# A change to a kernel

A Trainium2 kernel in raw Bass. Each change is traced through the code before it is run; then its result is given, and at the end why.

## The inputs

The reference program's inputs, by name, type and shape:

~~~text
L0_attn_x: float32 [4, 1024, 128]
L0_attn_qkv_w: float32 [128, 384]
L0_attn_qkv_b: float32 [384]
L0_attn_out_w: float32 [128, 128]
L0_attn_out_b: float32 [128]
L0_ffn_router_w: float32 [8, 128]
L0_ffn_rg: float32 [8, 128, 512]
L0_ffn_ru: float32 [8, 128, 512]
L0_ffn_rd: float32 [8, 512, 128]
L0_ffn_sg: float32 [128, 1024]
L0_ffn_su: float32 [128, 1024]
L0_ffn_sd: float32 [1024, 128]
L1_attn_ln_gamma: float32 [128]
L1_attn_ln_beta: float32 [128]
L1_attn_Wq: float32 [128, 128]
L1_attn_bq: float32 [128]
L1_attn_Wk: float32 [128, 128]
L1_attn_bk: float32 [128]
L1_attn_Wv: float32 [128, 128]
L1_attn_bv: float32 [128]
L1_attn_Wo: float32 [128, 128]
L1_attn_bo: float32 [128]
L1_attn_mu: float32 [1, 1, 1, 1]
L1_ffn_wqkv: float32 [2, 128, 1536]
L1_ffn_q_scale: float32 [2, 64]
L1_ffn_k_scale: float32 [2, 64]
L1_ffn_wo: float32 [2, 512, 128]
L1_ffn_ln_g: float32 [2, 128]
L1_ffn_ln_b: float32 [2, 128]
L1_ffn_w1: float32 [2, 128, 682]
L1_ffn_b1: float32 [2, 682]
L1_ffn_w2: float32 [2, 341, 128]
L1_ffn_b2: float32 [2, 128]
L2_attn_g: float32 [1]
L2_attn_uv_w: float32 [640, 128]
L2_attn_gamma: float32 [2, 128]
L2_attn_beta: float32 [2, 128]
L2_attn_w_rel: float32 [255]
L2_attn_o_w: float32 [128, 256]
L2_attn_res_scale: float32 [128]
L2_ffn_router_w: float32 [8, 128]
L2_ffn_wg: float32 [8, 128, 512]
L2_ffn_wu: float32 [8, 128, 512]
L2_ffn_wd: float32 [8, 512, 128]
L3_attn_Wq: float32 [128, 128]
L3_attn_Wk: float32 [128, 128]
L3_attn_Wv: float32 [128, 128]
L3_attn_Wb: float32 [16, 128]
L3_attn_Wo: float32 [128, 128]
L3_attn_conv_q: float32 [128, 4]
L3_attn_conv_k: float32 [128, 4]
L3_attn_conv_v: float32 [128, 4]
L3_attn_o_norm_w: float32 [8]
L3_ffn_W1: float32 [128, 512]
L3_ffn_b1: float32 [512]
L3_ffn_quantum_phases: float32 [512]
L3_ffn_quantum_weights_real: float32 [512]
L3_ffn_quantum_weights_imag: float32 [512]
L3_ffn_W2: float32 [512, 128]
L3_ffn_b2: float32 [128]
~~~

## The kernel

This version passes the check below. Parts that the changes do not touch are left out, as marked.

~~~python
from contextlib import ExitStack
import numpy as np
import concourse.bass as bass
from concourse import mybir
F32 = mybir.dt.float32
BF16 = mybir.dt.bfloat16
I32 = mybir.dt.int32
ALU = mybir.AluOpType
ACT = mybir.ActivationFunctionType
AX = mybir.AxisListType.X
NT = 4096
NC = 32
NB = 4
T = 1024
# ... lines 15 to 21 left out
    def up(self, key=None, by=1):
        self.n += by
        self.at[key] = self.n
        return self.sem, by
class Rehearsal:
    def then_inc(self, sem, by):
        return self
# ... lines 29 to 36 left out
    def wait_ge(self, signal, key=LAST):
        if key is LAST:
            count = signal.n
        else:
            count = signal.at[key] if self.real else signal.at.get(key, 0)
        if self.met.get(signal, 0) < count:
            self.met[signal] = count
            if self.real:
                self.op.wait_ge(signal.sem, count)
class Banks:
    def __init__(self):
        self.of, self.until = {}, {}
    def take(self, e, bank, key, *until):
        for signal, event in self.until.get(bank, ()):
            e.wait_ge(signal, event)
        self.until[bank] = until
        self.of[key] = bank
        return bank
class Ring:
    def __init__(self, *banks):
        self.b, self.i = banks, 0
    def next(self):
        b = self.b[self.i % len(self.b)]
        self.i += 1
        return b
# ... lines 62 to 65 left out
    def sig(self, name):
        if name not in self.signals:
            self.signals[name] = Signal(self.ctx.enter_context(self.nc.semaphore(name)))
        return self.signals[name]
    def sb(self, shape, dt=F32, c=None):
        self.n += 1
        return (c or self.ctx).enter_context(self.nc.sbuf_tensor(f"t{self.n}", shape, dt))
# ... lines 73 to 75 left out
    def stage(self, pe=None, act=None, dve=None, pool=None, sp=None, keep=()):
# ... lines 77 to 108 left out
def program(nc, a, out):
    ctx = ExitStack()
    with ctx:
        core = Core(nc, ctx)
        sb, dram, stage, sig = core.sb, core.dram, core.stage, core.sig
        PS = ctx.enter_context(nc.psum_tensor("PS", [128, 8, 512], F32))
        PM, PV, SC = sig("pe_products"), sig("pe_weighted"), sig("pe_scores")
        AC, PW = sig("act_done"), sig("act_weights")
        DV, DG = sig("dve_done"), sig("dve_gated")
        PO = sig("pool_done")
        LD = sig("loaded")
        X = sb([128, NC, 128])
        ident = sb([128, 128])
        XN = sb([128, NC, 128])
        XT = sb([128, NT])
        stats = sb([128, NC, 6])
# ... lines 125 to 127 left out
        ring_s = sb([128, 128])
        def take(e, bank, key, *until):
            return core.banks.take(e, bank, key, *until)
        def bank(key):
            return core.banks.of[key]
        def bc3(v, n=NC, f=128):
            return v.unsqueeze(1).broadcast_to([128, n, f])
        def rows4(b):
            return PS[:, b, :].rearrange("p (c f) -> p c f", c=4)
        def chunk4(t, j):
            return t[:, 4 * j:4 * j + 4, :]
# ... lines 139 to 163 left out
        def turn_pe(e, src, tag, ring, wait, evac, n=NC):
# ... lines 165 to 180 left out
        def turn_dve_scaled(e, dst, tag, scale, bias, n=NC):
# ... lines 182 to 189 left out
        def norm_stage(src, dst, eps, tag, turned=None, load=None, scale=None, bias=None, counted=False,
                       pool=None, also_sp=None):
            def sp(e):
                load(e)
            def pe(e):
                if load:
                    e.wait_ge(LD, "x")
                def wait(j):
                    e.wait_ge(DV, (tag, 4 * j + 2))
                    e.wait_ge(AC, (tag, 4 * j + 3))
                turn_pe(e, dst, tag, Ring(*range(8)), wait, only_dve if scale is not None else alternate)
            def act(e):
                norm_act(e, src, dst, tag)
                if turned is not None and scale is None:
                    turn_act(e, turned, tag)
            def dve(e):
                if load:
                    e.wait_ge(LD, "x")
                norm_dve(e, src, dst, eps, tag, counted)
                if turned is None:
                    return
                if scale is None:
                    turn_dve(e, turned, tag)
                else:
                    turn_dve_scaled(e, turned, tag, scale, bias)
            stage(pe=pe if turned is not None else None, act=act, dve=dve, sp=sp if load else also_sp,
                  pool=pool)
        def attention(first, wq, wk, wv, bq, bk, bvb, wo, extra, load, row, mix=None, also=None):
            with ExitStack() as c:
# ... lines 219 to 261 left out
                PVB, MISC = 6, 7
# ... lines 263 to 549 left out
                    def then():
                        e.wait_ge(DV)
                        return e.op
# ... lines 553 to 691 left out
                            e.op.tensor_tensor(xo, rows4(bank((what, *i))), xo, ALU.add).then_inc(*DV.up(("proj", b, j)))
# ... lines 693 to 696 left out
                    def then():
                        e.wait_ge(PO)
                        return e.op
# ... lines 700 to 712 left out
                            e.op.tensor_tensor(X[:], X[:], bc3(row[:]), ALU.add).then_inc(*PO.up("bias"))
# ... lines 714 to 800 left out
        RT, GZ, SH = sig("route_in"), sig("zeros_out"), sig("shared_in")
# ... lines 802 to 909 left out
                def then():
                    e.wait_ge(DV)
                    return e.op
# ... lines 913 to 1078 left out
                    def order():
                        for x in range(3):
                            yield "fetch", x
                        yield "flip", 0
                        for x in range(8):
                            if x < 7:
                                yield "flip", x + 1
                            yield "up", x
                            if x:
                                yield "down", x - 1
                            if x + 3 < 8:
                                yield "fetch", x + 3
                        yield "down", 7
# ... lines 1092 to 1182 left out
                def order():
                    yield "route", 0, 0
                    for j in range(8):
                        for f in range(nf):
                            yield "up", j, f
                            i = nf * j + f
                            if i % 2 and i < 24:
                                yield ("sums" if i in (7, 11) else "route"), j, f
                        if j:
                            yield "down", j - 1, 0
                    yield "down", 7, 0
# ... lines 1194 to 1219 left out
                def act(e):
                    mix.route_act(e)
                    for what, j, f in order():
                        if what == "up":
                            i = nf * j + f
                            e.wait_ge(PM, ("g", j, f))
                            if i > 3:
                                e.wait_ge(DV, ((i - 4) // nf, (i - 4) % nf))
                            e.op.activation(SG[i % 4][:], PS[:, bank(("g", j, f)), :], ACT.Silu).then_inc(
                                *AC.up((j, f)))
                def dve(e):
                    steps = mix.route_dve(e)
                    for what, j, f in order():
                        if what == "route":
                            next(steps, None)
                        elif what == "up":
                            e.wait_ge(PM, ("u", j, f))
                            e.wait_ge(AC, (j, f))
                            if j > 1:
                                e.wait_ge(PM, ("d", j - 2))
                            e.op.tensor_tensor(H[j % 2][:, f, :], SG[(nf * j + f) % 4][:],
                                               PS[:, bank(("u", j, f)), :], ALU.mult).then_inc(*DV.up((j, f)))
                        elif what == "down":
                            e.wait_ge(PM, ("d", j))
                            xo = chunk4(X, j)
                            e.op.tensor_tensor(xo, rows4(bank(("d", j))), xo, ALU.add).then_inc(*DV.up(("x", j)))
# ... lines 1246 to 1253 left out
                def pe(e):
                    def wait(j):
                        e.wait_ge(DV, ("xa", 4 * j + 2))
                        e.wait_ge(AC, ("xa", 4 * j + 3))
                    turn_pe(e, XA, "xa", Ring(*range(8)), wait, only_dve)
                def act(e):
                    e.wait_ge(DV, "var")
                    e.op.activation(rs[:], rs[:], ACT.Sqrt).then_inc(*AC.up("root"))
                    e.wait_ge(DV, "var2")
                    e.op.activation(r2[:], r2[:], ACT.Sqrt).then_inc(*AC.up("root2"))
                    e.wait_ge(DV, "nm2")
                    for ch in range(1, NC, 2):
                        e.op.activation(XA[:, ch, :], X[:, ch, :], ACT.Identity, bias=n2[:, ch:ch + 1],
                                        scale=r2[:, ch:ch + 1]).then_inc(*AC.up(("xa", ch)))
                def dve(e):
                    def then():
                        e.wait_ge(DV)
                        return e.op
# ... lines 1272 to 1306 left out
        def local_layers(ahead):
# ... lines 1308 to 1312 left out
            with ExitStack() as c0:
# ... lines 1314 to 1569 left out
                            def then():
                                e.wait_ge(DV)
                                return e.op
# ... lines 1573 to 1682 left out
                def local_ffn(l):
                    with ExitStack() as c:
# ... lines 1685 to 1704 left out
                        def sp(e):
                            e.op.dma_start(wqkv[:], a["L1_ffn_wqkv"][1]).then_inc(*W1.up("w", 16))
                            load_wo(e, 1)
# ... lines 1708 to 1739 left out
                        def act(e):
# ... lines 1741 to 1744 left out
                            for what, j, k in order():
# ... lines 1746 to 1755 left out
                                elif what == "up":
# ... lines 1757 to 1760 left out
                                    e.op.activation(SG[k][0:n, :], PS[0:n, bank(("g", j, k)), :], ACT.Gelu,
                                                    bias=b1[0:n, 3 + k:4 + k]).then_inc(*AC.up((j, k)))
# ... lines 1763 to 1820 left out
                                e.op.tensor_tensor(to, to, bc3(b2[:], 4), ALU.add).then_inc(*PO.up(("rest", j)))
# ... lines 1822 to 1825 left out
        def layer_two():
            sc = 128.0 ** -0.5
            with ExitStack() as c:
# ... lines 1829 to 1840 left out
                with ExitStack() as c1:
                    XS = sb([128, NC, 128], c=c1)
                    sv, cc = sb([128, NC], c=c1), sb([128, NC], c=c1)
                    def sp(e):
                        e.op.dma_start(gg[:], a["L2_attn_g"].unsqueeze(0).broadcast_to([128, 1])).then_inc(
                            *LD.up("g", 16))
                        mix.consts(e)
                        for t, src in ((w, a["L2w"]), (gam, a["L2g"]), (rope, a["rope2"].rearrange("k p t -> p k t")),
                                       (w254, a["L2_attn_w_rel"][254:255].unsqueeze(0).broadcast_to([128, 1])),
                                       (wr, a["L2r2"]), (ow, a["L2o"]),
                                       (res, a["L2_attn_res_scale"].unsqueeze(0).broadcast_to([128, 128]))):
                            e.op.dma_start(t[:], src).then_inc(*GC.up("w", 16))
                    def pe(e):
                        ring = Ring(*range(8))
                        def rows(tag):
                            def wait(j):
                                e.wait_ge(DV, (tag, 4 * j + 2))
                                e.wait_ge(AC, (tag, 4 * j + 3))
                            return wait
                        turn_pe(e, XN, "xn", ring, rows("xn"), alternate)
                        turn_pe(e, XS, "xs", ring, rows("xs"), alternate)
                    def act(e):
                        e.wait_ge(DV, "var")
                        e.op.activation(rs[:], rs[:], ACT.Sqrt).then_inc(*AC.up("root"))
                        e.op.activation(sv[:], mv[:, :, 1], ACT.Sqrt).then_inc(*AC.up("spread"))
                        e.wait_ge(DV, "nm")
                        for ch in range(1, NC, 2):
                            e.op.activation(XN[:, ch, :], X[:, ch, :], ACT.Identity, bias=nm[:, ch:ch + 1],
                                            scale=rs[:, ch:ch + 1]).then_inc(*AC.up(("xn", ch)))
                        turn_act(e, XT, "xn")
                        e.wait_ge(DV, "cc")
                        for ch in range(1, NC, 2):
                            e.wait_ge(AC, ("xn", ch))
                            e.op.activation(XS[:, ch, :], XN[:, ch, :], ACT.Copy, scale=cc[:, ch:ch + 1]).then_inc(
                                *AC.up(("xs", ch)))
                        turn_act(e, XST, "xs")
                    def dve(e):
                        def then():
                            e.wait_ge(DV)
                            return e.op
# ... lines 1881 to 1904 left out
                def unit(bs):
                    route = bs[0] == 0
                    last = bs[-1]
                    with ExitStack() as c1:
# ... lines 1909 to 1920 left out
                        def order():
# ... lines 1922 to 1960 left out
                        def sp(e):
                            if route:
                                mix.zeros(e)
                                for x in range(mix.slots):
                                    mix.weights(e, x)
                        def pool(e):
                            if route:
# ... lines 1968 to 1971 left out
                                for j in range(NC // 4):
                                    e.wait_ge(PO)
                                    e.op.tensor_tensor(XR[:], chunk4(XN, j), bc3(res[:], 4), ALU.mult).then_inc(
                                        *PO.up())
                                    e.wait_ge(PO)
                                    e.op.tensor_tensor(chunk4(X, j), chunk4(X, j), XR[:], ALU.add).then_inc(
# ... lines 1978 to 1986 left out
                        def pe(e):
                            ring = Ring(0, 1, 2) if route else Ring(0, 1, 2, 3)
# ... lines 1989 to 1992 left out
                            for what, b, jb in order():
# ... lines 1994 to 1996 left out
                                elif what in ("base", "u"):
                                    for x, q in enumerate((0, 128) if what == "u" else (512, 640)):
                                        for hf in range(2):
                                            bk = take(e, ring.next(), (what, b, x, hf), (AC, (what, b, x, hf)))
# ... lines 2001 to 2003 left out
                                elif what == "v":
                                    for j in range(8):
                                        bk = take(e, ring.next(), ("v", b, j), (AC, ("v", b, j)))
                                        e.op.matmul(PS[:, bk, 0:256], XST[:, t0 + 128 * j:t0 + 128 * j + 128],
                                                    w[:, 256:512], start=True, stop=True).then_inc(*PM.up(("v", b, j)))
                                elif what == "score":
                                    e.wait_ge(DV, ("turned", b, 1))
                                    for hf in range(2):
                                        edge = jb < 2 and hf
                                        bk = take(e, ring.next(), ("s", b, jb, hf),
# ... lines 2014 to 2028 left out
                                elif what == "out":
                                    for j in range(2):
                                        bk = take(e, ring.next(), ("out", b, j), (DV, ("x", b, j)))
                                        e.wait_ge(DV, ("o", b, 1))
                                        for q in range(4):
                                            cs = slice((4 * j + q) * 128, (4 * j + q + 1) * 128)
# ... lines 2035 to 2038 left out
                        def act(e):
                            for what, b, jb in order():
                                if what in ("base", "u"):
                                    if what == "u" and b > bs[0]:
                                        e.wait_ge(DV, ("o", b - 1, 1))
                                    if what == "base" and b > bs[0]:
                                        e.wait_ge(DV, ("turned", b - 1, 1))
# ... lines 2046 to 2061 left out
                                elif what == "score":
# ... lines 2063 to 2066 left out
                                    for hf in range(2):
# ... lines 2068 to 2071 left out
                                        else:
                                            e.wait_ge(PM, ("s", b, jb, hf))
                                            t = e.op.activation(o, PS[:, bank(("s", b, jb, hf)), :], ACT.Relu,
                                                                scale=sc, bias=w254[:, 0:1])
# ... lines 2076 to 2078 left out
                        def dve(e):
                            def then():
                                e.wait_ge(DV)
                                return e.op
# ... lines 2083 to 2086 left out
                            for what, b, jb in order():
# ... lines 2088 to 2120 left out
                                elif what == "out":
                                    if route:
                                        e.wait_ge(PO, ("res", 2 * b + 1))
                                    for j in range(2):
                                        e.wait_ge(PM, ("out", b, j))
                                        xo = X[:, 8 * b + 4 * j:8 * b + 4 * j + 4, :]
                                        then().tensor_tensor(xo, rows4(bank(("out", b, j))), xo, ALU.add).then_inc(
# ... lines 2128 to 2137 left out
        def delta_net(ffn):
            C = 4
            NG = T // C
            G = 8
            NGR = NG // G
            HALF = NG // 2
            with ExitStack() as c:
                KL = sb([128, 8, C, NG], c=c)
# ... lines 2146 to 2148 left out
                XNf = XN[:].rearrange("p c f -> p (c f)")
# ... lines 2150 to 2156 left out
                with ExitStack() as c1:
                    cv = sb([128, 3, 4], c=c1)
                    wb = sb([128, 32], c=c1)
# ... lines 2160 to 2174 left out
                    GI, BI, KI, QI = sig("gram_in"), sig("beta_in"), sig("k_root_in"), sig("q_square_in")
# ... lines 2176 to 2188 left out
                    def sp(e):
# ... lines 2190 to 2211 left out
                        e.wait_ge(PO, "bias")
# ... lines 2213 to 2216 left out
                    def pe(e):
                        e.wait_ge(DV, "diagonals")
                        e.wait_ge(AC, "diagonals")
# ... lines 2220 to 2239 left out
                        for n, (k, b) in enumerate(work):
                            bk = 2 * (n % 2)
# ... lines 2242 to 2267 left out
                    def act(e):
                        e.wait_ge(CW)
                        for k in range(3):
                            for j in (1, 3):
                                e.op.activation(DG[:, k, j, :], ident[:], ACT.Copy, scale=cv[:, k, j:j + 1]).then_inc(
                                    *AC.up("diagonals"))
                        ffn.theta_act(e)
                        for n, (k, b) in enumerate(work):
# ... lines 2276 to 2287 left out
                            if k == 1:
                                e.wait_ge(AC, ("silu", n))
                                e.op.activation(XNf[:, T * b:T * b + T], SP[:, n % 3, :], ACT.Square).then_inc(
# ... lines 2291 to 2314 left out
                    def dve(e):
                        def then():
                            e.wait_ge(DV)
                            return e.op
# ... lines 2319 to 2324 left out
                        e.op.memset(wb[:], 0.0).then_inc(*DV.up())
                        e.wait_ge(CW)
                        for k in range(3):
                            for j in (0, 2):
                                e.op.tensor_scalar(DG[:, k, j, :], ident[:], cv[:, k, j:j + 1], None, ALU.mult
                                                   ).then_inc(*DV.up("diagonals"))
                        then().tensor_copy(wb[:, 0:16], w[:, 512:528]).then_inc(*DV.up())
# ... lines 2332 to 2391 left out
                    stage(pe=pe, act=act, dve=dve, pool=ffn.bias_pool, sp=sp)
                PP = sb([128, 128], c=c)
                KS = [BL[:, 256 * i:256 * i + 256].rearrange("p (n d c) -> p n d c", n=G, d=8) for i in range(2)]
                NS = [BL[:, 512 + 256 * i:768 + 256 * i].rearrange("p (n c d) -> p n c d", n=G, c=C) for i in range(2)]
                UP = [sb([128, G, 4, C, 9], c=c) for _ in range(2)]
                SO = [sb([128, 4, C, G], c=c) for _ in range(2)]
                ON = sb([128, 4, T // 2], c=c)
                OF = sb([128, NB, T // 2], c=c)
                RS = RK[:].rearrange("p (c n) -> p c n", c=C)
# ... lines 2401 to 2406 stand in the diff
                    return PS[:, x // 2, 160 * (x % 2):160 * (x % 2) + 160].rearrange("p (m d c) -> p m d c", m=4, d=8)
# ... lines 2408 to 2416 stand in the diff
                def brought(e, x, m):
                    for b in range(NB):
# ... lines 2419 to 2434 stand in the diff
                                            stop=m == 3)
                        t.then_inc(*PM.up(("ss", g)))
# ... lines 2437 to 2446 stand in the diff
                            lo = tokens(x).start + 128 * q
# ... lines 2448 to 2459 stand in the diff
                        for b in range(NB):
                            proj(x, b)
                def act(e):
                    def lay(g):
                        i, ns = g % 2, slice(G * g, G * g + G)
                        if g > 1:
                            e.wait_ge(DV, ("stepped", G * (g - 1) - 1))
# ... lines 2467 to 2470 left out
                        e.op.copy(KS[i][:], KL[:, :, :, ns].rearrange("p d c n -> p n d c")).then_inc(
                            *AC.up(("k", g)))
                    def square(g):
                        e.wait_ge(PO if g < NGR - 1 else DV, ("o", g))
                        if g > 1:
                            e.wait_ge(PM, ("ss", g - 2))
                        e.op.activation(SO[g % 2][:], WV[:, 8:12, :, G * g:G * g + G], ACT.Square).then_inc(
                            *AC.up(("square", g)))
                    def root(x):
# ... lines 2480 to 2492 stand in the diff
                            if g > 1:
# ... lines 2494 to 2499 stand in the diff
                    square(NGR - 1)
                    root(2)
                    e.wait_ge(DV, ("out", 2))
                    brought(e, 2, 1)
                def outputs(e, g, then, S):
                    ns = slice(G * g, G * g + G)
                    sh = SHs[g % 2].rearrange("p (n x c) -> p n x c", n=G, c=C + 1)
                    to = TO.rearrange("p (m n c d) -> p m n c d", m=4, n=G, c=C)
# ... lines 2508 to 2520 left out
                def dve(e):
                    def then():
                        e.wait_ge(DV)
                        return e.op
                    for lo in (0, 64):
                        e.op.tensor_tensor(PP[:, lo:lo + 64], ident[:, 0:64], ident[:, 64:128], ALU.add).then_inc(
                            *DV.up("pairs"))
                    e.op.memset(state(0)[:, :, :, C], 0.0).then_inc(*DV.up())
                    def mean(x):
                        lo, hi = PIECES[x]
                        e.wait_ge(QI)
                        e.wait_ge(PM, ("ss", hi // G - 1))
# ... lines 2533 to 2535 left out
                        ).then_inc(*DV.up(("mean", x)))
# ... lines 2537 to 2539 left out
                        then().reciprocal(rs_, rs_).then_inc(*DV.up(("recip", x)))
                    def normed(x):
# ... lines 2542 to 2547 stand in the diff
                            *DV.up(("out", x)))
                    def add(x, b):
# ... lines 2550 to 2557 stand in the diff
                        st = state(n)
                        un = PS[:, n % 8 // 2, 320 + 16 * (n % 2):336 + 16 * (n % 2)]
                        if n == G:
                            e.wait_ge(OW)
                            e.op.tensor_scalar(wo[:], wo[:], nw[:, 0:1], None, ALU.mult).then_inc(*DV.up("wo"))
                        for what, x, b in when.get(g, ()) if s == 0 else ():
                            if what == "mean":
                                mean(x)
                            elif what == "root":
                                root(x)
                            elif what == "out":
# ... lines 2569 to 2574 stand in the diff
                                             NS[i][:, s].unsqueeze(1).broadcast_to([128, 4, C, 8]),
                                             ALU.mult).then_inc(*DV.up())
                        e.wait_ge(AC, ("v", g))
# ... lines 2578 to 2593 left out
                    e.wait_ge(AC, ("kept", 2 * NGR - 1))
                    e.wait_ge(PO, ("o", NGR - 2))
                    outputs(e, NGR - 1, then, DV)
# ... lines 2597 to 2607 stand in the diff
                        return e.op
                    e.wait_ge(QI)
                    for g in range(NGR - 1):
                        e.wait_ge(AC, ("kept", 2 * g + 1))
                        outputs(e, g, then, PO)
                stage(pe=pe, act=act, dve=dve, pool=pool, sp=sp)
        class LastFfn:
            MAGIC = 12582912.0
            PI = 3.1415925
            TURN = 1 / (2 * np.pi)
            def __init__(self, c):
                self.w1 = sb([128, 512], c=c)
                self.w2 = sb([128, 4, 128], c=c)
                self.b2 = None
                (self.b1, self.th, self.wr, self.wi, self.z, self.n0, self.s_, self.co, self.A, self.wb) = [
                    sb([128, 4], c=c) for _ in range(10)]
                self.FW = sig("sine_in")
            def load(self, e):
                e.op.dma_start(self.b2, a["L3_ffn_b2"].unsqueeze(0).broadcast_to([128, 128])).then_inc(
                    *self.FW.up("w", 16))
                for t, name in ((self.b1, "b1"), (self.th, "quantum_phases"), (self.wr, "quantum_weights_real"),
                                (self.wi, "quantum_weights_imag")):
                    e.op.dma_start(t[:], a["L3_ffn_" + name].rearrange("(k p) -> p k", k=4),
                                   allow_slow_non_contiguous=True).then_inc(*self.FW.up("w", 16))
                e.op.dma_start(self.w1[:], a["L3_ffn_W1"]).then_inc(*self.FW.up("w", 16))
                e.op.dma_start(self.w2[:], a["L3_ffn_W2"].rearrange("(k p) f -> p k f", p=128)).then_inc(
                    *self.FW.up("w", 16))
            def bias_pool(self, e):
                e.wait_ge(self.FW)
                for j in range(NB):
                    xo = X[:, 8 * j:8 * j + 8, :]
                    e.wait_ge(DV, ("products", j))
                    e.op.tensor_tensor(xo, xo, bc3(self.b2, 8), ALU.add).then_inc(*PO.up("bias"))
            def theta_act(self, e):
                s_, co, z = self.s_, self.co, self.z
                e.wait_ge(DV, "z")
                e.op.activation(s_[:], z[:], ACT.Sin).then_inc(*AC.up())
                e.op.activation(co[:], z[:], ACT.Abs).then_inc(*AC.up("abs"))
                e.wait_ge(DV, "quarter")
                e.op.activation(co[:], co[:], ACT.Sin).then_inc(*AC.up("cos"))
            def theta_dve(self, e):
                MAGIC, PI, TURN = self.MAGIC, self.PI, self.TURN
                b1, th, wr, wi, z, n0, s_, co, A, wb = (self.b1, self.th, self.wr, self.wi, self.z, self.n0, self.s_,
                                                        self.co, self.A, self.wb)
                C1 = 6.28125
                C2 = float(np.float32(np.round((2 * np.pi - C1) * 2 ** 20) / 2 ** 20))
                C3 = float(np.float32(2 * np.pi - C1 - C2))
                def then():
                    e.wait_ge(DV)
                    return e.op
                e.wait_ge(self.FW)
                e.op.tensor_copy(z[:], th[:]).then_inc(*DV.up())
                then().tensor_scalar(n0[:], z[:], TURN, MAGIC, ALU.mult, ALU.add).then_inc(*DV.up())
                then().tensor_scalar(n0[:], n0[:], MAGIC, None, ALU.subtract).then_inc(*DV.up())
# ... lines 2662 to 2665 left out
                then().scalar_tensor_tensor(out=wb[:], in0=b1[:], scalar=0.1, in1=z[:], op0=ALU.mult,
                                            op1=ALU.add).then_inc(*DV.up())
                then().tensor_scalar(wb[:], wb[:], TURN, None, ALU.mult).then_inc(*DV.up("turn"))
                e.wait_ge(AC, "abs")
                e.op.tensor_scalar(co[:], co[:], -1.0, float(np.pi / 2), ALU.mult, ALU.add).then_inc(
                    *DV.up("quarter"))
                e.wait_ge(AC, "cos")
                e.op.tensor_tensor(co[:], co[:], wr[:], ALU.mult).then_inc(*DV.up())
                then().tensor_tensor(s_[:], s_[:], wi[:], ALU.mult).then_inc(*DV.up())
# ... lines 2675 to 2772 stand in the diff
            cs_ = sb([128, 2, T], c=c)
            bv = sb([128, 128], c=c)
            wo = sb([128, 128], c=c)
            row = sb([128, 128], c=c)
            with ExitStack() as c1:
                mix = Mixture(c, c1, "L0_ffn_", ("rg", "ru", "rd"), "L0r", False, 8)
                sg, su, sd = sb([128, 1024], c=c1), sb([128, 1024], c=c1), sb([128, 8, 128], c=c1)
                def load_x(e):
                    e.op.dma_start(X[:], a["L0_attn_x"].rearrange("b (c p) f -> p (b c) f", p=128)).then_inc(
                        *LD.up("x", 16))
                    e.op.dma_start(ident[:], a["ident"]).then_inc(*LD.up("x", 16))
# ... lines 2784 to 2788 left out
                norm_stage(X, XN, 1e-5, "n0", XT, load_x, pool=mix.zero_pool)
# ... lines 2790 to 2798 left out
                def add_row(e):
                    e.wait_ge(LD)
                    e.op.tensor_tensor(X[:], X[:], bc3(row[:]), ALU.add).then_inc(*PO.up())
# ... lines 2802 to 2805 left out
        with ExitStack() as c0:
            ahead = LocalLoads(c0)
            with ExitStack() as c:
# ... lines 2809 to 2821 left out
                def first_norm(e):
                    for ch in range(NC):
                        e.op.tensor_scalar(XN[:, ch, :], X[:, ch, :], rs[:, ch:ch + 1], nm[:, ch:ch + 1], ALU.mult,
# ... lines 2825 to 2827 left out
                          (nmu[:, 0:1], gb[:, 4:5], mup), None, row, also=first_norm)
            local_layers(ahead)
        layer_two()
# ... lines 2831 to 2837 stand in the diff
    c = {}
    c["ident"] = _np.eye(128, dtype=f)
    c["ones"] = _np.ones((128, 128), f)
# ... lines 2841 to 2845 left out
    co, si = _np.cos(ang).astype(f).T, _np.sin(ang).astype(f).T
# ... lines 2847 to 2857 left out
    co, si = _np.cos(ang), _np.sin(ang)
# ... lines 2859 to 2873 left out
def _layouts(a):
# ... lines 2875 to 2880 left out
    bq, bk = b[0:128], b[128:256]
# ... lines 2882 to 2918 left out
~~~

## The check

Each version is built for the chip and then run in the instruction-level simulator with its race detector on. The run must end, and the outputs must be finite and agree with the reference within bounds. A version can fail by a data race, a semaphore race, a deadlock, NaN or inf, wrong values, a read of memory that it has not written, or a refusal by the build. The simulator fills memory that was never written with NaN and refuses most reads of bytes that still belong to an earlier tile.

## Change 1, to the kernel above

~~~diff
--- before.py
+++ after.py
@@ -2401,6 +2401,21 @@
                 SHs = [XNf[:, i * G * 160:(i + 1) * G * 160] for i in range(2)]
                 TO = XNf[:, 2 * G * 160:2 * G * 160 + G * 128]
                 OIN = [sig(f"delta_in{i}") for i in range(3)]
+                STORE = sig("stored")
+                MAGIC, TURN, FW = ffn.MAGIC, ffn.TURN, ffn.FW
+                w1, w2, b1, A, wb = ffn.w1, ffn.w2, ffn.b1, ffn.A, ffn.wb
+                RT, ST = sb([128, 512], c=c), XNf[:, 2 * G * 160 + G * 128:NT]
+                DC, DA = ring_s, stats[:].rearrange("p c s -> p (c s)")[:, 0:128]
+                wbs, MG = sb([128, 4], c=c), sb([128, 2], c=c)
+                HID, REST = 6, 7
+                NEAR = 1 - 2e-6
+                def hidden_rows(j, k):
+                    if j < 5:
+                        t = (ON[:].rearrange("p m n -> p (m n)"), OF[:].rearrange("p m n -> p (m n)"))[j % 2]
+                        return t[:, 512 * k:512 * k + 512].rearrange("p (q n) -> p q n", q=4)
+                    return KL[:, 4 * (j % 2) + k, :, 0:128]
+                def down_bank(j):
+                    return 5 if j < 4 else 4 if j < 7 else 0
                 ss = [PS[:, 4 + h, :].rearrange("p (c n) -> p c n", c=C) for h in range(2)]
                 def state(n):
                     x = n % 8
@@ -2408,9 +2423,12 @@
                 PIECES = ((0, HALF), (HALF, HALF + 96), (HALF + 96, NG))
                 when = {19: [("mean", 0, 0)], 20: [("root", 0, 0)], 21: [("out", 0, 0)], 30: [("mean", 1, 0)],
                         31: [("root", 1, 0), ("out", 1, 0)]}
-                for b in range(NB):
-                    when.setdefault(23 + b, []).append(("proj", 0, b))
-                    when.setdefault(24 + b, []).append(("add", 0, b))
+                for b, g in enumerate((22, 23, 25, 26)):
+                    when.setdefault(g, []).append(("proj", 0, b))
+                    when.setdefault(g + 1, []).append(("add", 0, b))
+                for j in range(7):
+                    when.setdefault(4 * j + 4, []).append(("down", 0, j))
+                    when.setdefault(4 * j + 5, []).append(("whole", 0, j))
                 def tokens(x):
                     lo, hi = PIECES[x]
                     return slice(lo % HALF * C, lo % HALF * C + (hi - lo) * C)
@@ -2419,16 +2437,60 @@
                         e.op.dma_start(OF[64 * m:64 * m + 64, b, tokens(x)], ON[halves(b, m), :, tokens(x)]).then_inc(
                             *OIN[x].up("in", 16))
                 def sp(e):
+                    xo = out.rearrange("b (c p) f -> p (b c) f", p=128)
                     for x in range(3):
                         e.wait_ge(DV, ("out", x))
                         if x == 1:
                             e.wait_ge(PM, ("proj", 0, NB - 1))
                         for m in range(1 if x == 2 else 2):
                             brought(e, x, m)
+                        if x == 0:
+                            for b in range(NB):
+                                e.wait_ge(DV, ("x", 0, b))
+                                e.wait_ge(DV, ("whole", 2 * b))
+                                e.op.dma_start(chunk4(xo, 2 * b), chunk4(X, 2 * b)).then_inc(*STORE.up("out", 16))
+                    for b in range(NB):
+                        e.wait_ge(DV, ("x", 1, b))
+                        cs = slice(8 * b + 4, 8 * b + 7)
+                        e.op.dma_start(xo[:, cs, :], X[:, cs, :]).then_inc(*STORE.up("out", 16))
+                    e.wait_ge(DV, "x")
+                    for b in range(NB):
+                        cs = slice(8 * b + 7, 8 * b + 8)
+                        e.op.dma_start(xo[:, cs, :], X[:, cs, :]).then_inc(*STORE.up("out", 16))
+                    e.wait_ge(STORE, "out")
                 def pe(e):
                     e.wait_ge(DV, "pairs")
+                    e.wait_ge(FW)
+                    def hidden(i):
+                        j, k = i // 4, i % 4
+                        take(e, HID, ("h", i), (AC, ("relu", i)))
+                        e.op.matmul(PS[:, HID, :], w1[:, 128 * k:128 * k + 128], XT[:, 512 * j:512 * j + 512],
+                                    start=True, stop=True).then_inc(*PM.up(("h", i)))
+                    def rest(i):
+                        j, k = i // 4, i % 4
+                        take(e, REST, ("r", i), (AC, ("sin", i)))
+                        e.op.matmul(PS[:, REST, :], w1[:, 128 * k:128 * k + 128], XT[:, 512 * j:512 * j + 512],
+                                    start=True, stop=False)
+                        e.wait_ge(AC, ("turns", i))
+                        e.op.matmul(PS[:, REST, :], DC[:], RT[:], start=False, stop=True).then_inc(*PM.up(("r", i)))
+                    def full(i):
+                        e.wait_ge(AC, ("sin", i))
+                        e.op.matmul(PS[:, HID, :], DA, ST, start=False, stop=True).then_inc(
+                            *PM.up(("full", i)))
+                    def down(j):
+                        b = take(e, down_bank(j), ("d", j), (DV, ("whole", j)))
+                        if j == 4:
+                            e.wait_ge(DV, ("mean", 0))
+                        e.wait_ge(AC, ("relu", 4 * j + 3))
+                        for q in range(4):
+                            for k in range(4):
+                                t = e.op.matmul(PS[:, b, q * 128:(q + 1) * 128], hidden_rows(j, k)[:, q, :],
+                                                w2[:, k, :], start=k == 0, stop=k == 3)
+                        t.then_inc(*PM.up(("d", j)))
                     def sums(g):
                         e.wait_ge(AC, ("square", g))
+                        if g == NGR // 2:
+                            e.wait_ge(DV, ("whole", 3))
                         x = G * g % HALF
                         for m in range(4):
                             t = e.op.matmul(ss[g // (NGR // 2)][:, :, x:x + G], PP[:], SO[g % 2][:, m], start=m == 0,
@@ -2437,10 +2499,12 @@
                     def proj(x, b):
                         n = (PIECES[x][1] - PIECES[x][0]) * C // 128
                         if x < 2:
-                            bk = take(e, 6 + b % 2, ("proj", x, b), (DV, ("x", x, b)))
+                            bk = take(e, 6 + b % 2 if x else 4, ("proj", x, b), (DV, ("x", x, b)))
                             at_ = 0
                         else:
                             bk, at_ = 4, 128 * b
+                            e.wait_ge(DV, ("x", 0, NB - 1))
+                            e.wait_ge(DV, ("whole", 6))
                         e.wait_ge(OIN[x], "in")
                         e.wait_ge(DV, "wo")
                         for q in range(n):
@@ -2448,12 +2512,19 @@
                             t = e.op.matmul(PS[:, bk, at_ + q * 128:at_ + (q + 1) * 128], OF[:, b, lo:lo + 128], wo[:],
                                             start=True, stop=True)
                         t.then_inc(*PM.up(("proj", x, b)))
+                    e.wait_ge(AC, "diagonals")
                     for g in range(NGR):
+                        hidden(g)
                         for what, x, b in when.get(g, ()):
                             if what == "proj":
                                 proj(x, b)
+                            elif what == "down":
+                                down(b)
+                        rest(g)
+                        full(g)
                         if g > 1:
                             sums(g - 2)
+                    down(7)
                     sums(NGR - 2)
                     sums(NGR - 1)
                     for x in (1, 2):
@@ -2480,13 +2551,37 @@
                         e.wait_ge(DV, ("mean", x))
                         rs_ = RS[:, :, PIECES[x][0]:PIECES[x][1]]
                         e.op.activation(rs_, rs_, ACT.Sqrt).then_inc(*AC.up(("root", x)))
+                    def turns(i):
+                        e.wait_ge(PM, ("h", i))
+                        e.op.activation(RT[:], PS[:, HID, :], ACT.Identity, bias=wb[:, i % 4:i % 4 + 1],
+                                        scale=0.1 * TURN).then_inc(*AC.up())
+                        e.op.activation(DA, ident[:], ACT.Copy, scale=A[:, i % 4:i % 4 + 1]).then_inc(*AC.up())
+                        for x in range(2):
+                            e.wait_ge(AC)
+                            e.op.activation(RT[:], RT[:], ACT.Identity, bias=MG[:, x:x + 1]).then_inc(
+                                *AC.up(("turns", i)))
+                    def sine(i):
+                        e.wait_ge(PM, ("r", i))
+                        e.op.activation(ST, PS[:, REST, :], ACT.Sin, bias=wbs[:, i % 4:i % 4 + 1],
+                                        scale=0.1 * NEAR).then_inc(*AC.up(("sin", i)))
+                    def relu(i):
+                        j, k = i // 4, i % 4
+                        e.wait_ge(PM, ("full", i))
+                        if j > 1:
+                            e.wait_ge(PM, ("d", j - 2))
+                        e.op.activation(hidden_rows(j, k), PS[:, HID, :].rearrange("p (q n) -> p q n", q=4), ACT.Relu,
+                                        bias=b1[:, k:k + 1]).then_inc(*AC.up(("relu", i)))
                     lay(0)
+                    e.wait_ge(FW)
+                    e.wait_ge(DV, "near")
+                    e.op.activation(DC[:], ident[:], ACT.Copy, scale=-1 / (0.1 * TURN)).then_inc(*AC.up("diagonals"))
                     for g in range(NGR):
                         if g + 1 < NGR:
                             lay(g + 1)
                         for what, x, b in when.get(g, ()):
                             if what == "mean":
                                 root(x)
+                        turns(g)
                         for x in range(2):
                             u = 2 * g + x
                             e.wait_ge(DV, ("stepped", 4 * u + 3))
@@ -2494,6 +2589,10 @@
                                 e.wait_ge(PO, ("outs", g - 2))
                             e.op.copy(SHs[g % 2][:, 640 * x:640 * x + 640].rearrange("p (a n) -> p a n", a=2),
                                       PS[:, 2 * (u % 2):2 * (u % 2) + 2, 0:320]).then_inc(*AC.up(("kept", u)))
+                            if x:
+                                relu(g)
+                            else:
+                                sine(g)
                         if g > 1:
                             square(g - 2)
                     square(NGR - 2)
@@ -2542,6 +2641,8 @@
                         lo, hi = PIECES[x]
                         if x:
                             e.wait_ge(OIN[0], "in")
+                        else:
+                            e.wait_ge(PM, ("d", 4))
                         then().tensor_tensor(
                             ON[:, :, tokens(x)].rearrange("p m (n c) -> p m c n", c=C), WV[:, 8:12, :, lo:hi],
                             RS[:, :, lo:hi].unsqueeze(1).broadcast_to([128, 4, C, hi - lo]), ALU.mult).then_inc(
@@ -2550,8 +2651,16 @@
                         n = (PIECES[x][1] - PIECES[x][0]) * C // 128
                         c0 = 8 * b + PIECES[x][0] * C // 128
                         e.wait_ge(PM, ("proj", x, b))
-                        e.op.tensor_tensor(X[:, c0:c0 + n, :], rows4(6 + b % 2)[:, 0:n], X[:, c0:c0 + n, :], ALU.add
-                                           ).then_inc(*DV.up(("x", x, b)))
+                        then().tensor_tensor(X[:, c0:c0 + n, :], rows4(bank(("proj", x, b)))[:, 0:n],
+                                             X[:, c0:c0 + n, :], ALU.add).then_inc(*DV.up(("x", x, b)))
+                    def whole(j):
+                        e.wait_ge(PM, ("d", j))
+                        then().tensor_tensor(chunk4(X, j), rows4(down_bank(j)), chunk4(X, j), ALU.add).then_inc(
+                            *DV.up(("whole", j)))
+                    e.wait_ge(FW)
+                    e.op.tensor_scalar(wbs[:], wb[:], 2 * np.pi * NEAR, None, ALU.mult).then_inc(*DV.up())
+                    e.op.memset(MG[:, 0:1], MAGIC).then_inc(*DV.up())
+                    e.op.memset(MG[:, 1:2], -MAGIC).then_inc(*DV.up("near"))
                     for n in range(NG):
                         g, s, u = n // G, n % G, n // 4
                         i = g % 2
@@ -2569,6 +2678,8 @@
                                 normed(x)
                             elif what == "add":
                                 add(x, b)
+                            elif what == "whole":
+                                whole(b)
                         e.wait_ge(AC, ("nw", g))
                         then().tensor_tensor(UP[i][:, s, :, :, 0:8],
                                              st[:, :, :, C].unsqueeze(2).broadcast_to([128, 4, C, 8]),
@@ -2597,11 +2708,12 @@
                     mean(2)
                     root(2)
                     normed(2)
+                    whole(7)
                     for b in range(NB):
                         add(1, b)
                     e.wait_ge(PM, ("proj", 2, NB - 1))
                     xo = X[:].rearrange("p (b c) f -> p b c f", b=NB)[:, :, 7, :]
-                    e.op.tensor_tensor(xo, rows4(4), xo, ALU.add).then_inc(*DV.up("x"))
+                    then().tensor_tensor(xo, rows4(4), xo, ALU.add).then_inc(*DV.up("x"))
                 def pool(e):
                     def then():
                         e.wait_ge(PO)
@@ -2675,98 +2787,6 @@
                 then().tensor_tensor(A[:], co[:], s_[:], ALU.add).then_inc(*DV.up())
                 then().scalar_tensor_tensor(out=A[:], in0=A[:], scalar=0.1, in1=wi[:], op0=ALU.mult,
                                             op1=ALU.mult).then_inc(*DV.up())
-        def phase_ffn(ffn):
-            STORE = sig("stored")
-            MAGIC, TURN, FW = ffn.MAGIC, ffn.TURN, ffn.FW
-            w1, w2, b1, A, wb = ffn.w1, ffn.w2, ffn.b1, ffn.A, ffn.wb
-            with ExitStack() as c:
-                H = [sb([128, 4, 512], c=c) for _ in range(2)]
-                Wt = [sb([128, 2, 512], c=c) for _ in range(3)]
-                Yt = [sb([128, 2, 512], c=c) for _ in range(2)]
-                def order():
-                    for n in range(19):
-                        if n < 16:
-                            yield "up", n
-                        if 0 < n < 17:
-                            yield "tail", n - 1
-                        if 1 < n < 18:
-                            yield "relu", n - 2
-                        if n > 3 and n % 2 == 0:
-                            yield "down", (n - 4) // 2
-                def sp(e):
-                    xo = out.rearrange("b (c p) f -> p (b c) f", p=128)
-                    for j in range(8):
-                        e.wait_ge(DV, ("x", j))
-                        e.op.dma_start(chunk4(xo, j), chunk4(X, j)).then_inc(*STORE.up("out", 16))
-                    e.wait_ge(STORE, "out")
-                def pe(e):
-                    ring, ring2 = Ring(0, 2, 4), Ring(6, 7)
-                    e.wait_ge(FW)
-                    for what, n in order():
-                        if what == "up":
-                            b = take(e, ring.next(), ("h", n), (DV, ("tail", n)), (AC, ("turns", n)))
-                            for x in range(2):
-                                k = 2 * (n % 2) + x
-                                t = e.op.matmul(PS[:, b + x, :], w1[:, 128 * k:128 * k + 128],
-                                                XT[:, 512 * (n // 2):512 * (n // 2) + 512], start=True, stop=True)
-                            t.then_inc(*PM.up(("h", n)))
-                        elif what == "down":
-                            j = n
-                            b = take(e, ring2.next(), ("d", j), (DV, ("x", j)))
-                            e.wait_ge(AC, ("relu", 2 * j + 1))
-                            for q in range(4):
-                                for k in range(4):
-                                    t = e.op.matmul(PS[:, b, q * 128:(q + 1) * 128],
-                                                    H[j % 2][:, k, q * 128:(q + 1) * 128], w2[:, k, :], start=k == 0,
-                                                    stop=k == 3)
-                            t.then_inc(*PM.up(("d", j)))
-                def act(e):
-                    for what, n in order():
-                        if what == "up":
-                            b = bank(("h", n))
-                            e.wait_ge(PM, ("h", n))
-                            if n > 2:
-                                e.wait_ge(DV, ("tail", n - 3))
-                            for x in range(2):
-                                k = 2 * (n % 2) + x
-                                e.op.activation(Wt[n % 3][:, x, :], PS[:, b + x, :], ACT.Identity,
-                                                bias=wb[:, k:k + 1], scale=0.1 * TURN).then_inc(*AC.up(("turns", n)))
-                        elif what == "tail":
-                            e.wait_ge(DV, ("part", n))
-                            e.op.activation(Wt[n % 3][:], Wt[n % 3][:], ACT.Sin, scale=-2 * np.pi * (1 - 1.2e-7)
-                                            ).then_inc(*AC.up(("sin", n)))
-                        elif what == "relu":
-                            e.wait_ge(DV, ("tail", n))
-                            for x in range(2):
-                                k = 2 * (n % 2) + x
-                                h = H[n // 2 % 2][:, k, :]
-                                e.op.activation(h, h, ACT.Relu, bias=b1[:, k:k + 1]).then_inc(*AC.up(("relu", n)))
-                def dve(e):
-                    def then():
-                        e.wait_ge(DV)
-                        return e.op
-                    for what, n in order():
-                        if what == "up":
-                            w, y = Wt[n % 3], Yt[n % 2]
-                            e.wait_ge(AC, ("turns", n))
-                            e.op.tensor_scalar(y[:], w[:], MAGIC, MAGIC, ALU.add, ALU.subtract).then_inc(*DV.up())
-                            then().tensor_tensor(w[:], y[:], w[:], ALU.subtract).then_inc(*DV.up(("part", n)))
-                        elif what == "tail":
-                            b = bank(("h", n))
-                            j = n // 2
-                            e.wait_ge(AC, ("sin", n))
-                            if j > 1:
-                                e.wait_ge(PM, ("d", j - 2))
-                            for x in range(2):
-                                k = 2 * (n % 2) + x
-                                e.op.scalar_tensor_tensor(out=H[j % 2][:, k, :], in0=Wt[n % 3][:, x, :],
-                                                          scalar=A[:, k:k + 1], in1=PS[:, b + x, :], op0=ALU.mult,
-                                                          op1=ALU.add).then_inc(*DV.up(("tail", n)))
-                        elif what == "down":
-                            xo = chunk4(X, n)
-                            e.wait_ge(PM, ("d", n))
-                            e.op.tensor_tensor(xo, rows4(bank(("d", n))), xo, ALU.add).then_inc(*DV.up(("x", n)))
-                stage(pe=pe, act=act, dve=dve, sp=sp)
         with ExitStack() as c:
             w = sb([128, 640], c=c)
             bqk = sb([128, 4], c=c)
@@ -2831,7 +2851,6 @@
         with ExitStack() as c:
             ffn = LastFfn(c)
             delta_net(ffn)
-            phase_ffn(ffn)
 def _constants():
     import numpy as _np
     f = _np.float32
~~~

### Trace

1. Hunks in order.
 - Setup: `STORE`, ffn aliases, new `RT` (2 KiB), `wbs`, `MG`. `ST` = XNf tail, `DC` = ring_s, `DA` = stats. HID is bank 6, REST bank 7. `hidden_rows` lies in ON/OF/KL, `down_bank` is 5/4/0.
 - `when`: proj at g = 22, 23, 25, 26, adds one later, down j at 4j+4, whole j at 4j+5.
 - sp: output stores.
 - pe: `hidden`, `rest`, `full`, `down`, waits in `sums`, and `proj` on bank 4.
 - act: `turns`, `sine`, `relu`, `DC`.
 - dve: `wbs`, `MG`, `whole`, wait on d4 in `normed`, `then()` on adds.
 - `phase_ffn` and its call are removed.

2. Ranges. 2·G·160 = 2560, plus 1024 = 3584, so `ST` is 3584..4095, 512 columns, clear of both SHs and `TO`. Flattened stats has 192 columns and `DA` takes 128. ON and OF each hold 2048 floats, and `512 * k + 512` ends at 2048. `KL[:, 4 * (j % 2) + k, :, 0:128]` is [128, 4, 128], the same form relu writes and down reads. Shapes close.

3. Arithmetic. RT = 0.1·TURN·h + wb, then ±MAGIC gives the nearest whole number r. REST = h − r/(0.1·TURN). Sin takes NEAR·(0.1h + 2π·wb − 2πr), the same angle as the removed code, inside π with about 6e-6 to spare. Float32 error at these sizes is some 1e-6 or less. `full` adds diag(A)·ST onto h in bank 6, and relu adds b1. The formula agrees with the removed one.

4. Does `full` with `start=False` accumulate? `hidden(i)` wrote all 512 columns of bank 6 with start=True, and nothing else is put in bank 6 until `take` for the next h. The Trainium skill's PSUM page says a matmul without the first flag adds where the bit is set, and that the stop flag has no effect. On the chip it adds. Bank 7 holds one group only, so its second matmul adds too.

5. Banks 6 and 7 between engines. ACT reads bank 6 in `turns(i)` after PM ("h", i). PE writes it again in `full(i)` after AC ("sin", i), which counts beyond turns. ACT reads it in relu after PM ("full", i), and the next hidden waits relu i. Bank 7: rest(i) waits sin(i−1), and sine waits r(i). No overlap. proj(1, b) on banks 6 and 7 inherits relu 31 and sin 31 through `take`.

6. RT, DA and ST reuse. turns(i+1) waits PM ("h", i+1), issued after full(i). Matmuls complete in order, so the reads of RT, DA and ST by rest(i) and full(i) are over. sine(i+1) follows that. The two MAGIC passes each have `e.wait_ge(AC)`. DA is written before them, so ("turns", i) covers it.

7. Bank 5. down 0..3 come at g = 4, 8, 12, 16, each released by `whole`. sums(16) is the first use of the second half, in trip g = 18. It waits ("whole", 3), which DVE issues at g = 17. Closed.

8. Bank 4. sums 0..15 finish in PE trip 17, and mean(0) reads at DVE g = 19. down(4) at g = 20 waits ("mean", 0). Then the chain is whole 4 (21), proj 0 (22), add 0 (23), proj 1 (23), add 1 (24), down 5 (24), whole 5 (25), proj 2 (25), add 2 (26), proj 3 (26), add 3 (27), down 6 (28), whole 6 (29). Each `take` carries the preceding DV event. proj(2, b) bypasses take, but waits ("x", 0, 3) and ("whole", 6). No conflict.

9. Bank 0 for down(7), while the state ring uses banks 0..3. state(256) maps to slot 0, so the last step may write bank 0. down(7) waits ("relu", 31). ACT issues relu(31) after kept 63, whose wait is stepped 4·63+3 = 255, and kept 62, the last copy of banks 0 and 1, is earlier. The printed lines put down(7) after the scan. The writes inside a step lie in left-out lines.

10. Deadlock on trip g? hidden(g) needs relu(g−1). turns(g) needs h(g), and rest needs turns(g). sine needs r(g) and stepped 8g+3, full needs sine, relu needs full and stepped 8g+7. DVE in trip 4j+5 needs d(j), which PE issues in trip 4j+4 after relu(4j+3). Each edge goes to an earlier point.
 For g = 22, proj(0, 0) needs OIN[0], sent by SP after out 0 at DVE g = 21. That needs d4, from PE trip 20. In trip 25 proj 2 waits whole 5, whose d5 came from trip 24. SP blocks on whole 6 (g = 29) before serving out 1 (g = 31), and nothing before g = 29 needs SP again. At the tail, square 31 follows DVE's own outputs, sums 31 follows, then mean 2, out 2, whole 7 and the adds. down(7) precedes those sums and needs only relu 31. No cycle.

11. Hidden rows against ON and OF. j = 0, 2, 4 use ON, and j = 1, 3 use OF. relu waits d(j−2) from j = 2. normed(0) writes ON only after PM ("d", 4). SP's copy into OF follows out 0, hence d4 and so d3. proj(0) reads OF later. Closed.

12. KL reuse for j = 5, 6, 7, from ACT trip 20. `lay(15)`, the last read of columns n < 128, ran on ACT in trip 14, and later lays read n ≥ 128. j = 7 waits d5. The bodies of `outputs` are left out. If they read KL, groups below 16 are bounded by kept's wait on ("outs", g − 2), which in trip 20 covers g = 18.

13. X and the stores. whole 2b covers chunks 8b..8b+3, add(0, b) the same. whole 2b+1 covers 8b+4..8b+7, add(1, b) 8b+4..8b+6, and the last op 8b+7. Every DVE add has `then()`, and the only `e.op` forms among the new DVE lines write `wbs` and separate columns of `MG`. SP waits both events for the first half. ("x", 1, b) comes after whole 7 in DV order, and "x" is last. Together the stores cover all 32 chunks. `STORE` is waited only at its total.

14. First writers. MG and wbs precede "near", which ACT waits before DC and the first turns. `e.wait_ge(AC, "diagonals")` on PE precedes `hidden(0)`. FW gates w1 and w2. wb and A come from theta_dve in the previous stage, and the DV count of "near" covers it. Rebinding `wb` happens after the first stage call that used the 32-column tile. Is ring_s used in this stage? Printed lines show no such use, and left-out lines could.

15. Legality. Matmuls write fp32 PSUM, within one bank. ACT and DVE take PSUM inputs singly, and GpSimd gets no PSUM operand. Space grows by about 2 KiB in delta_net. The total cannot be formed, as several tiles are left out.

16. Forecast. Every traced access is ordered, and the angle algebra agrees. The riskiest new access is down(7) in bank 0, closed by `e.wait_ge(AC, ("relu", 4 * j + 3))`. The remainder of doubt is space and hidden aliases of ring_s, stats and KL. The version is expected to pass.

Verdict before the run: it passes the check (chance of passing: 77 in 100).

### Result

The version failed with a data race.

~~~text
RaceCondition: Single-core race (core 0)
WRITE(t3) without proper synchronization with prior op READ(t3) that updates q_square_in to 80, but this WRITE only waited on q_square_in >= 0. The prior op is SDMA packets on HWDGE queue of SP (qSPDynamicHW) engines 0,1,2,3,4,5,6,7,8,9,10,11,12,13,14,15 (#1166 on engine 0).
Prior Instruction I-34315 :  SP DMACopy out=[dt.float32@t352_set+65536:[[1024, 16], [1, 1024]]] in=[dt.float32@t3_set+3072:[[4096, 16], [1, 1024]]] queue=qSPDynamicHW mode=Copy oob_is_err=True cce_op=AluOpType.bypass single_packet=False ant_dge_precooked=False  update:S[q_square_in]+=16
Current Instruction I-34892 : ACT Activation wait:S[pe_products]>=1979 out=[dt.float32@t3_set+3584:[[4096, 128], [1, 512]]] in=[dt.float32@PS_set+3584:[[4096, 128], [1, 512]], dt.float32@t371_set:[[4, 128], [1, 1]], 0.09999980000000001, 0] func=ActivationFunctionType.Sin  update:S[act_done]++1
~~~

## Why change 1 failed

Another version passed the same check. Against the failing version (the hunks that bear on the fault; 2 others are left out):

~~~diff
--- before.py
+++ after.py
@@ -2573,6 +2574,7 @@
                                         bias=b1[:, k:k + 1]).then_inc(*AC.up(("relu", i)))
                     lay(0)
                     e.wait_ge(FW)
+                    e.wait_ge(QI)
                     e.wait_ge(DV, "near")
                     e.op.activation(DC[:], ident[:], ACT.Copy, scale=-1 / (0.1 * TURN)).then_inc(*AC.up("diagonals"))
                     for g in range(NGR):
~~~

The message names the pair. A DMA on the SP queue, left in flight from the previous stage, reads `t3` at columns 3072..4095 of 16 partitions and raises `q_square_in` to 80. ACT's `Sin` then writes `t3` from column 3584, 512 columns wide, so all 512 lie inside that read.

`t3` is `XN`. The change places `ST` in `XNf[:, 2 * G * 160 + G * 128:NT]`, which is 3584..4095, and `sine` writes it. Before the first `sine`, ACT waits on `FW` and on AC, DV and PM events, but never on `QI`. The message says so: `waited on q_square_in >= 0`. In the passing kernel nothing printed in this stage wrote those columns: `TO` ends at 3584, and Pool waits `e.wait_ge(QI)` before its outputs.

The repair's `e.wait_ge(QI)` in `act` orders the write after the full count, so it is a cure. Two other hunks are left out as not bearing on the fault.

The deciding rule is in the Trainium skill's DMA page and the message: only the full semaphore count shows a DMA is finished. A chip has the same unordered pair. If the DMA were late it would carry sines in place of squares of q. How often that would happen is not run.

The trace in hindsight. Step 2 went wrong: "clear of both SHs and `TO`" tested `ST` only against its neighbours in the new stage. Step 6 then ordered reuse of `ST` within that stage, and step 14 looked only for first writers and for other users of ring_s. No step asked who last read XNf in the stage before, and a DMA can outlive its stage.

The printed code gave signs of it. `XNf[:, T * b:T * b + T]` receives `ACT.Square`, and for b = 3 that is 3072..4095. `QI` is `sig("q_square_in")`. Pool and `mean` both carry `e.wait_ge(QI)`, while `act` has none before `sine`.

Step 16's "Every traced access is ordered" was therefore false for `ST`. It placed the riskiest access in bank 0 and its doubt in ring_s, stats and KL, leaving XN out. Step 4's accumulation onto a group already closed with `stop=True` follows the PSUM page for the chip. How the simulator treats it is not shown by this run.

To carry over. When a change gives part of an old buffer to a new writer on another engine, list the DMAs of the previous stage that still read those columns, and find that engine's own wait, direct or through another event, for their full semaphore count.
